# Transformer block: causal relative-position attention, then a top-2 expert layer

A Trainium2 kernel in raw Bass, and a series of changes to it. Each change is traced through the code, then its result is given.

The attention part runs 4 groups of 2 batches; a group has 4 row tiles of 8 quads of four heads, and each quad is cut into units of `HEADS_OF` heads. At build time `schedule()` places the `rel`, `av`, `rv` and output steps in slots and gives each a bank of `misc_ps`, and every engine except gpsimd, which goes quad by quad, walks the same slots in its own program order. For each unit the tensor engine makes scores in one of three `qk_ps` banks, the vector engine adds `near` and takes the minimum, the scalar engine applies the exponential, and the transposed probabilities go to `pT` for `av`. `sp` loads `qkb` and `vb` per group and carries the `rel` results through `w_slots` into `near`. Within this part, order between engines comes from counted semaphores such as `qkb_in`, `v_in`, `rel_done` and `exp_done`.

## The inputs

The reference program's inputs, by name, type and shape:

~~~text
L0_attn_x: float32 [8, 512, 128]
L0_attn_w_attn: float32 [128, 384]
L0_attn_w_proj: float32 [128, 128]
L0_attn_embk: float32 [128, 8]
L0_attn_embv: float32 [128, 8]
L0_ffn_gate_w: float32 [8, 128]
L0_ffn_gate_bias: float32 [8]
L0_ffn_w1: float32 [8, 128, 128]
L0_ffn_w3: float32 [8, 128, 128]
L0_ffn_w2: float32 [8, 128, 128]
L0_ffn_sw1: float32 [256, 128]
L0_ffn_sw3: float32 [256, 128]
L0_ffn_sw2: float32 [128, 256]
~~~

## The kernel

This version passes the check below. Parts that the changes do not touch are left out, as marked.

~~~python
from contextlib import ExitStack
import numpy as np
import concourse.bass as bass
from concourse import mybir
F32 = mybir.dt.float32
BF16 = mybir.dt.bfloat16
ALU = mybir.AluOpType
ACT = mybir.ActivationFunctionType
AX = mybir.AxisListType
P = 128
B, T, C = 8, 512, 128
H, D = 16, 8
NI = T // P
NREL = 128
TILES = B * NI
SCALE = 1.0 / np.sqrt(np.float32(D))
EPS = 1e-5
BIG = 1e30
GB = 2
G = B // GB
NH = GB * H
QUADS = NH // 4
Q_PART = [0, 0, 1, 1, 2, 0]
K_PART = [0, 1, 0, 1, 0, 2]
NPART = len(Q_PART)
KR = D * NPART
VD = D + 1
E = 8
TOPK = 2
NSH = 2
CH = 512
GI = G * NI
NQ = GI * QUADS
NEAR = 5
RSLOTS = 5
WSLOTS = 8
PROBS = 5
MINS = 32
MISC = 3
HEADS_OF = [4, 2, 1, 1]
UNITS = [(q, w) for q in range(NQ) for w in range(4 // HEADS_OF[q // QUADS % NI])]
NU = len(UNITS)
FIRST = [UNITS.index((q, 0)) for q in range(NQ)] + [NU]
def row(q):
    return q // QUADS % NI
def last(q):
    return FIRST[q + 1] - 1
def heads_before(m):
    return sum(HEADS_OF[row(q)] for q, w in UNITS[:m])
HEADS_BEFORE = [heads_before(m) for m in range(NU + 1)]
def rel_slots():
    at = []
    for q in range(NQ):
        ahead = 5 if row(q) == 0 else 6
        at.append(max(0, FIRST[q] - ahead, *at[-1:]))
    return at
REL_SLOT = rel_slots()
RVN = 4
AV_LAG = 5
RV_TAIL = (7, 8, 9, 10)
def rv_slot(e, c):
    if e + 1 < GI:
        return last(QUADS * (e + 1) + (3 if row(QUADS * (e + 1)) == 0 else 1) + c) + AV_LAG
    return NU - 1 + RV_TAIL[c]
SLOTS = rv_slot(GI - 1, RVN - 1) + 14
def schedule():
    due = []
    for q in range(NQ):
        due.append((REL_SLOT[q], 1, ("rel", q)))
        due.append((last(q) + AV_LAG, 0, ("av", q)))
    for e in range(GI):
        for c in range(RVN):
            due.append((rv_slot(e, c), 2, ("rv", e, c)))
        for n, op in enumerate((("yt", e, 0), ("yt", e, 1), ("yb", e), ("pj", e))):
            due.append((rv_slot(e, RVN - 1) + (2, 3, 5, 7)[n], 3, op))
    due.sort(key=lambda d: d[:2])
    ops = [[] for m in range(SLOTS)]
    bank, before, holder = {}, {}, [None] * MISC
    free = [0] * MISC
    late = {}
    for m in range(SLOTS):
        for item in [d for d in due if d[0] <= m]:
            slot, rank, (kind, *what) = item
            line = "post" if rank == 3 else kind
            if late.get(line) == m or (kind == "rel" and m and any(op[0] == "rel" for op in ops[m])):
                continue
            use, hold = (kind, *what), 1 if kind in ("rel", "yb") else 2
            if kind == "av":
                use, hold = ("av", what[0] // 4), (last(what[0] + 3) + AV_LAG - m + 2 if what[0] % 4 == 0 else 0)
            if kind == "rv":
                use, hold = ("rv", what[0]), (rv_slot(what[0], RVN - 1) - m + 2 if what[1] == 0 else 0)
            if use not in bank:
                n = min(range(MISC), key=lambda k: (free[k], k))
                if free[n] > m and m:
                    late[line] = m
                    continue
                bank[use] = n
                if holder[n] is not None:
                    before[use] = holder[n]
                holder[n], free[n] = use, m + hold
            ops[m].append((kind, *what))
            due.remove(item)
    assert not due
    return ops, bank, before
OPS, BANK, BEFORE = schedule()
SLOT_OF = {op: m for m in range(SLOTS) for op in OPS[m]}
REL_AT = [SLOT_OF["rel", q] for q in range(NQ)]
READ_AT = [max(REL_AT[q] + 3, FIRST[max(q - NEAR + 1, 0)]) if REL_AT[q] else 0 for q in range(NQ)]
def on_act(m):
    q, w = UNITS[m]
    return row(q) > 0 and w % 2 == 1
COPIES = {flag: [0] + [sum(on_act(n) == flag for n in range(m + 1)) for m in range(NU)] for flag in (True, False)}
def wait(engine, signal, n):
    if n > 0:
        engine.wait_ge(signal, n)
def qkv_part(nc, t, x, w_attn, w_proj, e_k, e_k127, e_k127h, e_v, e_v127, part_of_row, qk_rows, v_dram, w_slots):
    with ExitStack() as ctx:
        sb = lambda name, shape, dt: ctx.enter_context(nc.sbuf_tensor(name, shape, dt))
        sem = lambda name: ctx.enter_context(nc.semaphore(name))
        ps = lambda name, shape: ctx.enter_context(nc.psum_tensor(name, shape, F32))
        GT = GB * NI
# ... lines 122 to 175 left out
        NOUT = 2 * NPART + 1
# ... lines 177 to 179 left out
            def load_x(g):
                lot = slice(g * GT, (g + 1) * GT)
                sp.dma_start(xs[:, lot, :], x_tiles[:, lot, :]).then_inc(x_in[g], 16)
# ... lines 183 to 260 left out
            def stats(g):
                lot = slice(g * GT, (g + 1) * GT)
                act.wait_ge(xc_done, g + 1)
                wait(act, ssq_done, g)
                nc.scalar.activation(sq[:, :, :], xs[:, lot, :], ACT.Square).then_inc(sq_done, 1)
                act.wait_ge(ssq_done, g + 1)
                act.wait_ge(bias_done, 1)
                nc.scalar.activation(stat[:, 4, lot], stat[:, 2, lot], ACT.Sqrt, bias=eps[:, 0:1],
                                     scale=1.0 / C).then_inc(sd_done, 1)
            def copy_turned(g):
                h = g % 2
                wait(act, v_ready, g - 1)
                for n in range(2):
                    act.wait_ge(xT_ready, 2 * g + 1 + n)
                    nc.scalar.activation(xnT[:, h, n * 512:(n + 1) * 512], xT_ps[:, n, :], ACT.Copy).then_inc(xnT_done, 1)
# ... lines 276 to 298 left out
        def _(dve):
# ... lines 300 to 362 left out
            for g in range(G):
                if g + 1 < G:
                    stats(g + 1)
                else:
                    tables()
                split(g)
def attention_part(nc, t, x, qk_rows, v_dram, w_slots, x1_dram):
    with ExitStack() as ctx:
        sb = lambda name, shape, dt: ctx.enter_context(nc.sbuf_tensor(name, shape, dt))
        ps = lambda name, shape: ctx.enter_context(nc.psum_tensor(name, shape, F32))
        sem = lambda name: ctx.enter_context(nc.semaphore(name))
        ident, te, tv, wp, qkb, near = t["ident"], t["te"], t["tv"], t["wp"], t["qkb"], t["near"]
        vb = sb("vb", [P, 2, GB * NI, H * VD], F32)
        xr = sb("xr", [P, 2, GB, C], F32)
        relS = sb("relS", [P, RSLOTS, 2, P, 2], F32)
# ... lines 378 to 391 left out
        misc_ps = ps("misc_ps", [P, MISC, 512])
        qkb_in = [sem(f"qkb_in{n}") for n in range(QUADS)]
        v_in = [sem(f"v_in{n}") for n in range(2)]
        xr_in = [sem(f"xr_in{n}") for n in range(2)]
# ... lines 396 to 420 left out
        x_tiles = x.rearrange("b (i p) c -> p b i c", p=P)
        x1_tiles = x1_dram.rearrange("b (i p) c -> p b i c", p=P)
        def wait_copied(engine, m):
            wait(engine, pTa_done, COPIES[True][m + 1])
            wait(engine, pTv_done, COPIES[False][m + 1])
        READ = {
            "rel": lambda q: (rel_done, q + 1),
            "av": lambda n: (av_copied, n + 1),
            "rv": lambda e: (rvn_done, e + 1),
            "yt": lambda e, b: (ysum_done, GB * e + b + 1),
            "yb": lambda e: (ynT_done, e + 1),
            "pj": lambda e: (x1_done, e + 1),
        }
        def take(pe, *use):
            if use in BEFORE:
                kind, *what = BEFORE[use]
                pe.wait_ge(*READ[kind](*what))
            return misc_ps[:, BANK[use], :]
        def misc(*use):
            return misc_ps[:, BANK[use], :]
        with nc.Block() as block:
            @block.sync
            def _(sp):
                def load_qk(g, u):
                    if g:
                        sp.wait_ge(qk_ready, last(GI // G * QUADS * (g - 1) + QUADS * (NI - 1) + u) + 1)
                    b, h = divmod(4 * u, H)
                    src = qk_rows[:, :, h:h + 4, g * GB + b, :, :].rearrange("r d h k t -> (r d) h (k t)")
                    dst = qkb[0:KR, 4 * u:4 * u + 4, :, :].rearrange("p h k t -> p h (k t)")
                    sp.dma_start(dst, src).then_inc(qkb_in[u], 16)
                def load_v(g):
                    if g >= 2:
                        sp.wait_ge(av_done, NI * QUADS * (g - 1))
                    sp.dma_start(vb[:, g % 2, :, :], v_dram[:, g * GB * NI:(g + 1) * GB * NI, :]).then_inc(v_in[g % 2], 16)
                def put_rel(q):
                    k = q % WSLOTS
                    sp.wait_ge(rel_done, q + 1)
                    if q >= WSLOTS:
                        sp.wait_ge(near_in[(q - WSLOTS) % NEAR], 16 * ((q - WSLOTS) // NEAR + 1))
                    whole = w_slots[k]
                    pitch = 4 * P * 2
                    dst = bass.AP(whole.tensor, whole.offset + 2, [[pitch + 2, P], [2 * P * 2, 2], [1, 2 * P]])
                    sp.dma_start(dst, relS[:, q % RSLOTS, :, :, :].rearrange("p a j h -> p a (j h)")).then_inc(w_out[k], 16)
                def get_near(q):
                    k = q % WSLOTS
                    c = P if row(q) == 0 else 0
                    sp.wait_ge(w_out[k], 16 * (q // WSLOTS + 1))
                    if q >= NEAR:
                        sp.wait_ge(min_done, HEADS_BEFORE[FIRST[q - NEAR + 1]])
                    sp.dma_start(near[:, q % NEAR, :, 2 * P + c:4 * P, :].rearrange("p a c h -> p a (c h)"),
                                 w_slots[k][:, :, c:2 * P, :].rearrange("p a c h -> p a (c h)")
                                 ).then_inc(near_in[q % NEAR], 16)
                def load_residual(e):
                    g, i = divmod(e, NI)
                    wait(sp, x1_done, e - 1)
                    sp.dma_start(xr[:, e % 2, :, :], x_tiles[:, g * GB:(g + 1) * GB, i, :]).then_inc(xr_in[e % 2], 16)
                def store(e):
                    g, i = divmod(e, NI)
                    sp.wait_ge(x1_done, e + 1)
                    sp.dma_start(x1_tiles[:, g * GB:(g + 1) * GB, i, :], x1[:, e % 2, :, :]).then_inc(x1_out[e % 2], 16)
                for u in range(3):
                    load_qk(0, u)
                for m in range(SLOTS):
                    for q in range(NQ):
                        if READ_AT[q] == m > 0:
                            get_near(q)
                    for q in range(NQ):
                        if REL_AT[q] == m:
                            put_rel(q)
                        if REL_AT[q] == m == 0:
                            if q + 3 < QUADS:
                                load_qk(0, q + 3)
                            if q:
                                get_near(q - 1)
                    if m == 0:
                        get_near(REL_AT.count(0) - 1)
                        for u in range(REL_AT.count(0) + 2, QUADS):
                            load_qk(0, u)
                        load_v(0)
                    for q in range(NQ):
                        if m == last(q) + 1 and row(q) == NI - 1 and q // QUADS // NI + 1 < G:
                            load_qk(q // QUADS // NI + 1, q % QUADS)
                        if m == last(q) + 8 and q % (NI * QUADS) == 0 and q // QUADS // NI + 1 < G:
                            load_v(q // QUADS // NI + 1)
                    for e in range(GI):
                        if m == SLOT_OF["yt", e, 0]:
                            load_residual(e)
                        if m == SLOT_OF["pj", e] + 3:
                            store(e)
                assert SLOT_OF["pj", GI - 1] + 3 < SLOTS
                for n in range(2):
                    sp.wait_ge(x1_out[n], 16 * GI // 2)
            @block.gpsimd
            def _(pool):
                def near_probs(q):
                    e, u = divmod(q, QUADS)
                    i = row(q)
                    wait_copied(pool, last(q))
                    if u == 0 and e >= 2:
                        pool.wait_ge(rv_ready, RVN * (e - 1))
                    dst = pcT[:, e % 2, :, 4 * u:4 * u + 4].rearrange("p t h -> p h t")
                    if i == 0:
                        nc.gpsimd.tensor_copy(dst, pT[:, q % 2, :, 0:P]).then_inc(pc_done, 1)
                        return
                    near_q = q - QUADS * (e // NI + 1)
                    wait(pool, pc_done, q)
                    nc.gpsimd.affine_select(out=ptmp[:, :, :], in_=pT[:, q % 2, :, (i - 1) * P:i * P],
                                            compare_op=ALU.is_gt, fill=0.0, base=0, pattern=[[0, 4], [-1, P]],
                                            channel_multiplier=1).then_inc(ptmp_done, 1)
                    pool.wait_ge(ptmp_done, near_q + 1)
                    nc.gpsimd.tensor_tensor(dst, ptmp[:, :, :], pT[:, q % 2, :, i * P:(i + 1) * P],
                                            ALU.add).then_inc(pc_done, 1)
                for q in range(NQ):
                    near_probs(q)
            @block.tensor
            def _(pe):
                def rel(q):
                    e, u = divmod(q, QUADS)
                    i = row(q)
                    if i == 0:
                        pe.wait_ge(qkb_in[u], 16 * (e // NI + 1))
                    bank = take(pe, "rel", q)
                    for h in range(4):
                        ins = nc.tensor.matmul(bank[:, h * P:(h + 1) * P], qkb[:, 4 * u + h, 0, i * P:(i + 1) * P],
                                               te[:, :], start=True, stop=True)
                    ins.then_inc(rel_ready, 1)
                def qk(m):
                    q, w = UNITS[m]
                    i, u = row(q), q % QUADS
                    wide = (i + 1) * P
                    wait(pe, exp_done, m - 2)
                    for h in range(HEADS_OF[i]):
                        n = 4 * u + HEADS_OF[i] * w + h
                        ins = nc.tensor.matmul(qk_ps[:, m % 3, h * wide:(h + 1) * wide],
                                               qkb[:, n, 0, i * P:(i + 1) * P], qkb[:, n, 1, 0:wide],
                                               start=True, stop=True)
                    ins.then_inc(qk_ready, 1)
                def tp(m):
                    q, w = UNITS[m]
                    i = row(q)
                    if m >= 2:
                        wait_copied(pe, m - 2)
                    pe.wait_ge(exp_done, m + 1)
                    for n in range(HEADS_OF[i] * (i + 1)):
                        ins = nc.tensor.transpose(tp_ps[:, m % 2, n * P:(n + 1) * P],
                                                  prob[:, m % PROBS, n * P:(n + 1) * P], ident[:, :])
                    ins.then_inc(tp_ready, 1)
                def av(q):
                    e, u = divmod(q, QUADS)
                    g, i = divmod(e, NI)
                    b, a = divmod(u, 4)
                    if a == 0:
                        take(pe, "av", q // 4)
                    if i == 0 and u == 0:
                        pe.wait_ge(v_in[g % 2], 16 * (g // 2 + 1))
                    bank = misc("av", q // 4)
                    wait_copied(pe, last(q))
                    for j in range(i + 1):
                        for h in range(4):
                            n = 4 * a + h
                            ins = nc.tensor.matmul(bank[32 * h:32 * h + VD, a * P:(a + 1) * P],
                                                   vb[:, g % 2, b * NI + j, n * VD:(n + 1) * VD],
                                                   pT[:, q % 2, h, j * P:(j + 1) * P],
                                                   start=(a == 0 and j == 0), stop=(a == 3 and j == i),
                                                   skip_group_check=True)
                    ins.then_inc(av_done, 1)
                def rv(e, c):
                    if c == 0:
                        pe.wait_ge(pc_done, QUADS * (e + 1))
                        take(pe, "rv", e)
                    bank = misc("rv", e)
                    lot = 32 // RVN
                    for a in range(lot * c, lot * (c + 1)):
                        for tq in range(4):
                            tau = 32 * tq + a
                            ins = nc.tensor.matmul(bank[32 * tq:32 * tq + NH, a * D:(a + 1) * D], pcT[:, e % 2, tau, :],
                                                   tv[:, tau, :], start=True, stop=True)
                    ins.then_inc(rv_ready, 1)
                def yt(e, b):
                    pe.wait_ge(av_copied, GB * e + b + 1)
                    bank = take(pe, "yt", e, b)
                    for u in range(4):
                        ins = nc.tensor.transpose(bank[:, u * P:(u + 1) * P], y[:, e % 2, b, u * P:(u + 1) * P],
                                                  ident[:, :])
                    ins.then_inc(yt_ready, 1)
                def yb(e):
                    pe.wait_ge(yn_done, GB * (e + 1))
                    bank = take(pe, "yb", e)
                    for b in range(GB):
                        ins = nc.tensor.transpose(bank[:, b * P:(b + 1) * P], yn[:, b, :], ident[:, :])
                    ins.then_inc(yb_ready, 1)
                def pj(e):
                    pe.wait_ge(ynT_done, e + 1)
                    bank = take(pe, "pj", e)
                    for b in range(GB):
                        ins = nc.tensor.matmul(bank[:, b * C:(b + 1) * C], ynT[:, b, :], wp[:, :], start=True, stop=True)
                    ins.then_inc(pj_ready, 1)
                do = {"rel": rel, "av": av, "rv": rv, "yt": yt, "yb": yb, "pj": pj}
                for kind, *what in OPS[0]:
                    do[kind](*what)
                for m in range(SLOTS):
                    if m < NU:
                        qk(m)
                    if 0 <= m - 3 < NU:
                        tp(m - 3)
                    for kind, *what in OPS[m] if m else []:
                        do[kind](*what)
            @block.scalar
            def _(act):
                def rel_copy(q):
                    act.wait_ge(rel_ready, q + 1)
                    if q >= RSLOTS:
                        k = q - RSLOTS
                        act.wait_ge(w_out[k % WSLOTS], 16 * (k // WSLOTS + 1))
                    nc.scalar.activation(relS[:, q % RSLOTS, :, :, :].rearrange("p a j h -> p a h j"),
                                         misc("rel", q).rearrange("p (a h j) -> p a h j", a=2, h=2),
                                         ACT.Copy).then_inc(rel_done, 1)
                def pT_copy(m):
                    q, w = UNITS[m]
                    i = row(q)
                    n, wide = HEADS_OF[i], (i + 1) * P
                    act.wait_ge(tp_ready, m + 1)
                    wait(act, av_done, q - 1)
                    wait(act, pc_done, q - 1)
                    nc.scalar.activation(pT[:, q % 2, n * w:n * (w + 1), 0:wide],
                                         tp_ps[:, m % 2, 0:n * wide].rearrange("p (h s) -> p h s", h=n),
                                         ACT.Copy).then_inc(pTa_done, 1)
                def exp(m):
                    i = row(UNITS[m][0])
                    wide = (i + 1) * P
                    wait(act, tp_ready, m - PROBS + 1)
                    act.wait_ge(min_done, HEADS_BEFORE[m + 1])
                    for h in range(HEADS_OF[i]):
                        k = HEADS_BEFORE[m] + h
                        ins = nc.scalar.activation(prob[:, m % PROBS, h * wide:(h + 1) * wide],
                                                   qk_ps[:, m % 3, h * wide:(h + 1) * wide], ACT.Exp,
                                                   bias=nmin[:, k % MINS:k % MINS + 1], scale=-1.0)
                    ins.then_inc(exp_done, 1)
                def av_copy(n):
                    e, b = divmod(n, GB)
                    act.wait_ge(av_done, 4 * n + 4)
                    if e >= 2:
                        act.wait_ge(yt_ready, n - 2 * GB + 1)
                    nc.scalar.activation(y[:, e % 2, b, :], misc("av", n), ACT.Copy).then_inc(av_copied, 1)
                def turned_copy(e):
                    act.wait_ge(yb_ready, e + 1)
                    wait(act, pj_ready, e)
                    nc.scalar.activation(ynT[:, :, :], misc("yb", e)[:, 0:GB * P].rearrange("p (b t) -> p b t", b=GB),
                                         ACT.Copy).then_inc(ynT_done, 1)
                for kind, q in OPS[0]:
                    rel_copy(q)
                for m in range(SLOTS):
                    if 0 <= m - 4 < NU and on_act(m - 4):
                        pT_copy(m - 4)
                    if m < NU:
                        exp(m)
                    for kind, *what in OPS[m] if m else []:
                        if kind == "rel":
                            rel_copy(*what)
                        if kind == "av" and what[0] % 4 == 3:
                            av_copy(what[0] // 4)
                        if kind == "yb":
                            turned_copy(*what)
            @block.vector
            def _(dve):
                def pT_copy(m):
                    q, w = UNITS[m]
                    i = row(q)
                    n, wide = HEADS_OF[i], (i + 1) * P
                    dve.wait_ge(tp_ready, m + 1)
                    wait(dve, av_done, q - 1)
                    wait(dve, pc_done, q - 1)
                    nc.vector.tensor_copy(pT[:, q % 2, n * w:n * (w + 1), 0:wide],
                                          tp_ps[:, m % 2, 0:n * wide].rearrange("p (h s) -> p h s", h=n)
                                          ).then_inc(pTv_done, 1)
                def scores_min(m):
                    q, w = UNITS[m]
                    i = row(q)
                    wide = (i + 1) * P
                    dve.wait_ge(qk_ready, m + 1)
                    if w == 0:
                        dve.wait_ge(near_in[q % NEAR], 16 * (q // NEAR + 1))
                    for h in range(HEADS_OF[i]):
                        k = HEADS_BEFORE[m] + h
                        a, r = divmod(HEADS_OF[i] * w + h, 2)
                        scores = qk_ps[:, m % 3, h * wide:(h + 1) * wide]
                        nc.vector.tensor_tensor_reduce(out=scores, in0=scores, in1=near[:, q % NEAR, a, 4 * P - wide:4 * P, r],
                                                       scale=1.0, scalar=3e38, op0=ALU.add, op1=ALU.min,
                                                       accum_out=nmin[:, k % MINS:k % MINS + 1]).then_inc(min_done, 1)
                def near_values(e):
                    dve.wait_ge(rv_ready, RVN * (e + 1))
                    wait(dve, ysum_done, GB * e)
                    nc.vector.transpose(rvn[:, :, :].rearrange("p n d -> p d n"),
                                        misc("rv", e)[:, 0:32 * D].rearrange("p (t d) -> p d t", d=D)).then_inc(rvn_done, 1)
# ... lines 715 to 730 left out
                def residual(e):
                    dve.wait_ge(xr_in[e % 2], 16 * (e // 2 + 1))
                    dve.wait_ge(pj_ready, e + 1)
                    wait(dve, x1_out[e % 2], 16 * (e // 2))
                    nc.vector.tensor_tensor(x1[:, e % 2, :, :],
                                            misc("pj", e)[:, 0:GB * C].rearrange("p (b c) -> p b c", b=GB),
                                            xr[:, e % 2, :, :], ALU.add).then_inc(x1_done, 1)
                for m in range(SLOTS):
                    if 0 <= m - 4 < NU and not on_act(m - 4):
                        pT_copy(m - 4)
                    if m < NU:
                        scores_min(m)
                    for kind, *what in OPS[m - 1] if m else []:
                        if kind == "rv" and what[1] == RVN - 1:
                            near_values(what[0])
                        if kind == "yt":
# ... lines 747 to 749 left out
def expert_part(nc, t, x1_dram, gate_w, gate_bias, w1, w3, w2, out):
    NM = NSH + E
    with ExitStack() as ctx:
        sb = lambda name, shape, dt: ctx.enter_context(nc.sbuf_tensor(name, shape, dt))
        signals = []
        def sem(name):
            signals.append(ctx.enter_context(nc.semaphore(name)))
            return signals[-1]
        ps = lambda name, shape: ctx.enter_context(nc.psum_tensor(name, shape, F32))
        CT = CH // P
        NG = 4
        LT = TILES // NG
        TURNS = 2
        CHUNKS = TILES // CT // TURNS
        NY = E + 1
        AC = 1 + CT * E
# ... lines 766 to 794 left out
        w_in = ctx.enter_context(nc.semaphore("w2_in"))
        x1_in = [ctx.enter_context(nc.semaphore(f"x1_in{n}")) for n in range(NG)]
        order_done = ctx.enter_context(nc.semaphore("order_done"))
        sum_done = ctx.enter_context(nc.semaphore("sum2_done"))
        mean_done = ctx.enter_context(nc.semaphore("mean2_done"))
        xc_done = ctx.enter_context(nc.semaphore("xc2_done"))
        ssq_done = ctx.enter_context(nc.semaphore("ssq2_done"))
        var_done = ctx.enter_context(nc.semaphore("var2_done"))
        sd_done = ctx.enter_context(nc.semaphore("sd2_done"))
        rstd_done = ctx.enter_context(nc.semaphore("rstd2_done"))
# ... lines 805 to 819 left out
        out_done = [sem(f"out_done2{n}") for n in range(2)]
        cleared = range(min(q.num for q in signals), max(q.num for q in signals) + 1)
        def additions(k):
            return AC * (k // NY) + 1 + CT * (k % NY) if k >= 0 else 0
        def held(c):
            return (c - 1) % 2
        def scales(dve, at, j, buf):
            wait(dve, xn_done, j - 1)
            nc.vector.tensor_copy(rch[:, buf, :], rstd[:, bass.ds(at, CT)]).then_inc(rch_done, 1)
        def normalise(act, at, j, buf):
            act.wait_ge(rch_done, j + 1)
            wait(act, xT_ready, j - 1)
            for n in range(CT):
                ins = nc.scalar.activation(xn[:, buf, n:n + 1, :], xc[:, bass.ds(at + n, 1), :], ACT.Copy,
                                           scale=rch[:, buf, n:n + 1])
            ins.then_inc(xn_done, 1)
        def turn_tiles(pe, j, buf):
            pe.wait_ge(xn_done, j + 1)
            wait(pe, xnT_done, j)
            for n in range(CT):
                ins = nc.tensor.transpose(xT_ps[:, n * P:(n + 1) * P], xn[:, buf, n, :], t["ident"][:, :])
            ins.then_inc(xT_ready, 1)
        def copy_turned(act, j, buf):
            act.wait_ge(xT_ready, j + 1)
            nc.scalar.activation(xnT[:, buf, :], xT_ps[:, :], ACT.Copy).then_inc(xnT_done, 1)
        def gate_scores(pe, j, buf):
            pe.wait_ge(xnT_done, j + 1)
            wait(pe, sh_done, j)
            for n in range(CT):
                ins = nc.tensor.matmul(lg_ps[:, n * E:(n + 1) * E], xnT[:, buf, n * P:(n + 1) * P], gw[:, :],
                                       start=True, stop=True)
            ins.then_inc(lg_ready, 1)
        def exponentials(act, j):
            act.wait_ge(sh_done, j + 1)
            nc.scalar.activation(score[:, :, :], lg[:, :, :], ACT.Exp).then_inc(ex_done, 1)
        NCHAIN = 2 + 3 + 5 * TOPK + TOPK - 1 + 1
        wide = lambda r: red[:, r, :].unsqueeze(2).to_broadcast([P, CT, E])
        rows = lambda v: v[:, :].unsqueeze(1).to_broadcast([P, CT, E])
        def chained(dve, j, first):
            step = [NCHAIN * j + first]
            def then(ins):
                step[0] += 1
                ins.then_inc(chain, 1)
                dve.wait_ge(chain, step[0])
            return then
        def gates_shift(dve, j):
            then = chained(dve, j, 0)
            lgp = lg_ps[:, 0:CT * E].rearrange("p (n e) -> p n e", e=E)
            dve.wait_ge(lg_ready, j + 1)
            then(nc.vector.tensor_reduce(red[:, 0, :], lgp, AX.X, ALU.max))
            nc.vector.tensor_tensor(lg[:, :, :], lgp, wide(0), ALU.subtract).then_inc(sh_done, 1)
        def gates_softmax(dve, j):
            then = chained(dve, j, 1)
            dve.wait_ge(ex_done, j + 1)
            then(nc.vector.tensor_reduce(red[:, 1, :], score[:, :, :], AX.X, ALU.add))
            then(nc.vector.reciprocal(red[:, 2, :], red[:, 1, :]))
            then(nc.vector.tensor_tensor(score[:, :, :], score[:, :, :], wide(2), ALU.mult))
            then(nc.vector.tensor_tensor(biased[:, :, :], score[:, :, :], rows(gb), ALU.add))
        def gates_pick(dve, j, r):
            then = chained(dve, j, 5 + 6 * r)
            then(nc.vector.tensor_reduce(red[:, 3 + 2 * r, :], biased[:, :, :], AX.X, ALU.max))
            then(nc.vector.tensor_tensor(tmp[:, :, :], biased[:, :, :], wide(3 + 2 * r), ALU.is_equal))
            then(nc.vector.tensor_tensor(tmp[:, :, :], tmp[:, :, :], rows(order), ALU.mult))
            then(nc.vector.tensor_reduce(red[:, 4 + 2 * r, :], tmp[:, :, :], AX.X, ALU.max))
            then(nc.vector.tensor_tensor(pick[:, r, :, :], tmp[:, :, :], wide(4 + 2 * r), ALU.is_equal))
            if r + 1 < TOPK:
                then(nc.vector.scalar_tensor_tensor(out=biased[:, :, :], in0=pick[:, r, :, :], scalar=-BIG,
                                                    in1=biased[:, :, :], op0=ALU.mult, op1=ALU.add))
        def gates_write(dve, j, buf):
            then = chained(dve, j, NCHAIN - 1)
            then(nc.vector.tensor_tensor(tmp[:, :, :], pick[:, 0, :, :], pick[:, 1, :, :], ALU.add))
            wait(dve, acc_done, AC * j)
            nc.vector.tensor_tensor(gates[:, buf, :, :], score[:, :, :], tmp[:, :, :],
                                    ALU.mult).then_inc(gates_done, 1)
# ... lines 894 to 897 left out
            def _(sp):
                for n in range(NG):
                    lot = slice(n * LT, (n + 1) * LT)
                    sp.dma_start(x1s[:, lot, :], x1_tiles[:, lot, :]).then_inc(x1_in[n], 16)
                for dst, src in ((gw[:, :], gate_w), (gb[:, :], gate_bias), (w1_sb[:, :, :], w1), (w3_sb[:, :, :], w3),
                                 (w2_sb[:, :, :], w2)):
                    sp.dma_start(dst, src).then_inc(w_in, 16)
            @block.gpsimd
            def _(pool):
                for e in range(E):
                    ins = nc.gpsimd.memset(order[:, e:e + 1], float(E - e))
                ins.then_inc(order_done, 1)
            @block.tensor
            def _(pe):
                turn_tiles(pe, 0, held(0))
                pe.wait_ge(w_in, 16 * 5)
                gate_scores(pe, 0, held(0))
            @block.scalar
            def _(act):
                for n in range(TILES):
                    act.wait_ge(xc_done, n // LT + 1)
                    wait(act, ssq_done, n - 3)
                    nc.scalar.activation(sq[:, n % 4, :], xc[:, n, :], ACT.Square,
                                         accum_out=stat[:, 2, n:n + 1]).then_inc(ssq_done, 1)
                act.wait_ge(var_done, 1)
                nc.scalar.activation(stat[:, 4, :], stat[:, 3, :], ACT.Sqrt).then_inc(sd_done, 1)
                normalise(act, 0, 0, held(0))
                copy_turned(act, 0, held(0))
                exponentials(act, 0)
# ... lines 927 to 953 left out
        with nc.Fori(0, TURNS) as g:
            def following(c):
                return (g * CHUNKS + c + 1) * CT if c + 1 < CHUNKS else ((g + 1) % TURNS) * CHUNKS * CT
            with nc.Block() as block:
                @block.sync
                def _(sp):
                    for c in range(CHUNKS):
                        sp.wait_ge(acc_done, (c + 1) * AC)
                        sp.dma_start(out_tiles[:, bass.ds((g * CHUNKS + c) * CT, CT), :],
                                     acc[:, c % 2, :, :]).then_inc(out_done[c % 2], 16)
                    for c in range(2):
                        sp.wait_ge(out_done[c], 16 * CHUNKS // 2)
                @block.tensor
                def _(pe):
                    def hidden(c, m):
                        k = NM * c + m
                        rhs = xnT[:, held(c), :]
                        if m == 0:
                            wait(pe, xnT_done, c)
                        wait(pe, silu_done, k - 1)
                        wait(pe, hT_done, k - 1)
                        nc.tensor.matmul(h1_ps[:, k % 2, :], w1_sb[:, m, :], rhs, start=True,
                                         stop=True).then_inc(h1_ready, 1)
                        nc.tensor.matmul(h3_ps[:, k % 2, :], w3_sb[:, m, :], rhs, start=True,
                                         stop=True).then_inc(h3_ready, 1)
                    def product(c, u):
                        k = NY * c + u
                        ms = (0, 1) if u == 0 else (u + 1,)
                        pe.wait_ge(hT_done, NM * c + ms[-1] + 1)
                        wait(pe, acc_done, additions(k - 2))
                        for n in range(CT):
                            for m in ms:
                                ins = nc.tensor.matmul(y_ps[:, k % 2, n * P:(n + 1) * P],
                                                       hT[:, (NM * c + m) % 4, n * P:(n + 1) * P], w2_sb[:, m, :],
                                                       start=(m == ms[0]), stop=(m == ms[-1]))
                        ins.then_inc(y_ready, 1)
                    for c in range(CHUNKS):
                        for m in range(NM):
                            hidden(c, m)
                            if m == 0 and c:
                                product(c - 1, NY - 1)
                            if m >= 2:
# ... lines 996 to 1018 left out
                def _(dve):
                    def hidden(c, m):
                        k = NM * c + m
                        dve.wait_ge(silu_done, k + 1)
                        dve.wait_ge(h3_ready, k + 1)
                        if k >= 4:
                            cb, mb = divmod(k - 4, NM)
                            dve.wait_ge(y_ready, NY * cb + max(mb - 1, 0) + 1)
                        nc.vector.tensor_tensor(hT[:, k % 4, :], silu[:, k % 2, :], h3_ps[:, k % 2, :],
                                                ALU.mult).then_inc(hT_done, 1)
                    def add(c, u):
                        k = NY * c + u
                        dve.wait_ge(y_ready, k + 1)
                        if u == 0:
                            wait(dve, out_done[c % 2], 16 * (c // 2))
                            ys = y_ps[:, k % 2, :].rearrange("p (n c) -> p n c", c=C)
                            nc.vector.tensor_tensor(acc[:, c % 2, :, :], ys,
                                                    x1s[:, bass.ds((g * CHUNKS + c) * CT, CT), :],
                                                    ALU.add).then_inc(acc_done, 1)
                            return
                        wait(dve, gates_done, c)
                        for n in range(CT):
                            dve.wait_ge(acc_done, AC * c + 1 + (CT * (u - 2) + n + 1 if u > 1 else 0))
                            nc.vector.scalar_tensor_tensor(out=acc[:, c % 2, n, :],
                                                           in0=y_ps[:, k % 2, n * P:(n + 1) * P],
                                                           scalar=gates[:, held(c), n, u - 1:u], in1=acc[:, c % 2, n, :],
                                                           op0=ALU.mult, op1=ALU.add).then_inc(acc_done, 1)
                    for c in range(CHUNKS):
                        for m in range(NM):
                            if m == 0:
                                scales(dve, following(c), c, c % 2)
                            hidden(c, m)
                            if m == 0 and c:
                                add(c - 1, NY - 1)
                            if m >= 2:
# ... lines 1054 to 1064 left out
def block_kernel(nc, x, w_attn, w_proj, e_k, e_k127, e_k127h, e_v, e_v127, part_of_row, gate_w, gate_bias, w1, w3, w2,
                 out):
    qk_rows = nc.dram_tensor("qk_rows", [NPART, D, H, B, 2, T], BF16, kind="Internal").ap()
    w_slots = nc.dram_tensor("w_slots", [WSLOTS, P, 2, 2 * P, 2], F32, kind="Internal").ap()
    v_dram = nc.dram_tensor("v_dram", [P, TILES, H * VD], F32, kind="Internal").ap()
    x1_dram = nc.dram_tensor("x1_dram", [B, T, C], F32, kind="Internal").ap()
    with ExitStack() as ctx:
        sb = lambda name, shape, dt: ctx.enter_context(nc.sbuf_tensor(name, shape, dt))
# ... lines 1073 to 1081 left out
def kernel(**inputs):
# ... lines 1083 to 1090 left out
    arrays = {
# ... lines 1092 to 1094 left out
        "e_k": np.tile(ek[::-1].T, (len(K_PART), 1)),
        "e_k127": np.tile(ek[-1], len(K_PART))[:, None],
        "e_k127h": np.repeat(ek[-1], H)[:, None],
        "e_v": ev[turn],
        "e_v127": np.broadcast_to(np.tile(ev[-1], H), (P, C)),
# ... lines 1100 to 1108 left out
    for name, v in arrays.items():
        v = np.ascontiguousarray(v)
        feed[f"in_{name}"] = v
        args.append(nc.dram_tensor(f"in_{name}", v.shape, mybir.dt.from_np(v.dtype), kind="ExternalInput").ap())
    args.append(nc.dram_tensor("out_0", x.shape, F32, kind="ExternalOutput").ap())
    block_kernel(nc, *args)
    r = run_bass_kernel_spmd(nc, [feed], core_ids=[0])
    return r.results[0]["out_0"]
~~~

## The check

Each version is built for the chip and then run in the instruction-level simulator with its race detector on. The run must end, and the outputs must be finite and agree with the reference within bounds. A version can fail by a data race (a PSUM bank conflict among them), a semaphore race, a deadlock, NaN or inf, wrong values, a read of memory that it has not written, or a refusal by the build. The simulator fills memory that was never written with NaN and refuses most reads of bytes that still belong to an earlier tile.

## Change 1, to the kernel above

This one passes the check and is taken as given; some later changes start from it.

~~~diff
--- before.py
+++ after.py
@@ -567,11 +567,11 @@
                     ins.then_inc(tp_ready, 1)
                 def av(q):
                     e, u = divmod(q, QUADS)
-                    g, i = divmod(e, NI)
+                    g, i = e // NI, row(q)
                     b, a = divmod(u, 4)
                     if a == 0:
                         take(pe, "av", q // 4)
-                    if i == 0 and u == 0:
+                    if e % NI == 0 and u == 0:
                         pe.wait_ge(v_in[g % 2], 16 * (g // 2 + 1))
                     bank = misc("av", q // 4)
                     wait_copied(pe, last(q))
~~~

## Change 2, on top of change 1

~~~diff
--- before.py
+++ after.py
@@ -38,11 +38,11 @@
 MINS = 32
 MISC = 3
 HEADS_OF = [4, 2, 1, 1]
-UNITS = [(q, w) for q in range(NQ) for w in range(4 // HEADS_OF[q // QUADS % NI])]
+UNITS = [(q, w) for q in range(NQ) for w in range(4 // HEADS_OF[NI - 1 - q // QUADS % NI])]
 NU = len(UNITS)
 FIRST = [UNITS.index((q, 0)) for q in range(NQ)] + [NU]
 def row(q):
-    return q // QUADS % NI
+    return NI - 1 - q // QUADS % NI
 def last(q):
     return FIRST[q + 1] - 1
 def heads_before(m):
@@ -51,7 +51,7 @@
 def rel_slots():
     at = []
     for q in range(NQ):
-        ahead = 5 if row(q) == 0 else 6
+        ahead = 8 if row(q) <= 1 else 10
         at.append(max(0, FIRST[q] - ahead, *at[-1:]))
     return at
 REL_SLOT = rel_slots()
@@ -471,11 +471,11 @@
                                  w_slots[k][:, :, c:2 * P, :].rearrange("p a c h -> p a (c h)")
                                  ).then_inc(near_in[q % NEAR], 16)
                 def load_residual(e):
-                    g, i = divmod(e, NI)
+                    g, i = e // NI, row(QUADS * e)
                     wait(sp, x1_done, e - 1)
                     sp.dma_start(xr[:, e % 2, :, :], x_tiles[:, g * GB:(g + 1) * GB, i, :]).then_inc(xr_in[e % 2], 16)
                 def store(e):
-                    g, i = divmod(e, NI)
+                    g, i = e // NI, row(QUADS * e)
                     sp.wait_ge(x1_done, e + 1)
                     sp.dma_start(x1_tiles[:, g * GB:(g + 1) * GB, i, :], x1[:, e % 2, :, :]).then_inc(x1_out[e % 2], 16)
                 for u in range(3):
@@ -498,7 +498,7 @@
                             load_qk(0, u)
                         load_v(0)
                     for q in range(NQ):
-                        if m == last(q) + 1 and row(q) == NI - 1 and q // QUADS // NI + 1 < G:
+                        if m == last(q) + 1 and row(q) == 0 and q // QUADS // NI + 1 < G:
                             load_qk(q // QUADS // NI + 1, q % QUADS)
                         if m == last(q) + 8 and q % (NI * QUADS) == 0 and q // QUADS // NI + 1 < G:
                             load_v(q // QUADS // NI + 1)
@@ -522,7 +522,7 @@
                     if i == 0:
                         nc.gpsimd.tensor_copy(dst, pT[:, q % 2, :, 0:P]).then_inc(pc_done, 1)
                         return
-                    near_q = q - QUADS * (e // NI + 1)
+                    near_q = q - QUADS * (e // NI)
                     wait(pool, pc_done, q)
                     nc.gpsimd.affine_select(out=ptmp[:, :, :], in_=pT[:, q % 2, :, (i - 1) * P:i * P],
                                             compare_op=ALU.is_gt, fill=0.0, base=0, pattern=[[0, 4], [-1, P]],
@@ -537,7 +537,7 @@
                 def rel(q):
                     e, u = divmod(q, QUADS)
                     i = row(q)
-                    if i == 0:
+                    if e % NI == 0:
                         pe.wait_ge(qkb_in[u], 16 * (e // NI + 1))
                     bank = take(pe, "rel", q)
                     for h in range(4):
~~~

The rows of each group are now taken from last to first, and `rel_slots` places each `rel` up to ten slots ahead of its quad. Two things are to be checked: whether the prologue issues `load_qk(0, u)` exactly once for each `u`, and whether `sp` issues each next-group `load_qk` before the `put_rel` whose `rel` waits on that load's `qkb_in`.

Row 3 has four units per quad, so quads 0 to 3 start at units 0, 4, 8 and 12. With `ahead` at 10 their slots are 0, 0, 0 and 2, and `REL_AT.count(0)` is 3. On `sp`, `for u in range(3):` loads u = 0, 1, 2; the three `put_rel` of slot 0 bring `load_qk(0, q + 3)` for u = 3, 4, 5; then `range(REL_AT.count(0) + 2, QUADS)` starts at 5. `load_qk(0, 5)` is issued twice. Between the two, `sp` waits only on `w_out`, never on `qkb_in[5]`, and the Trainium skill's DMA page says a shared queue does not order two DMAs. The two writes of that part of `qkb` race, and the extra 16 would satisfy group 1's wait for 32.

The second place holds another fault. `load_qk(1, 0)` stands at slot `last(24) + 1` = 81, while `rel(32)` lands in slot 80, one behind `rel(31)`. `put_rel(32)` waits for the scalar copy, the copy for `rel(32)`, and `rel(32)` for `qkb_in[0]` at 32. That circle closes at slot 80; the race comes first, in slot 0.

Verdict: it fails with a data race.

Result: the version failed with a data race.

~~~text
RaceCondition: Single-core race (core 0)
WRITE(qkb) without proper synchronization with prior op WRITE(qkb) that updates qkb_in5 to 16, but this WRITE only waited on qkb_in5 >= 0. Both are SDMA packets (numbered per (queue, engine) ring, over the whole run, in the order their producers registered them): prior is packets on HWDGE queue of SP (qSPDynamicHW) engines 0,1,2,3,4,5,6,7,8,9,10,11,12,13,14,15 (#81 on engine 0); current is packets on HWDGE queue of SP (qSPDynamicHW) engines 0,1,2,3,4,5,6,7,8,9,10,11,12,13,14,15 (#84 on engine 0): same ring (engine 0), but no packet from #81 up to (not including) #84 carries DMB or WB, and a bi [cut]
[cut]
~~~

## Change 3, on top of change 1

~~~diff
--- before.py
+++ after.py
@@ -38,11 +38,12 @@
 MINS = 32
 MISC = 3
 HEADS_OF = [4, 2, 1, 1]
-UNITS = [(q, w) for q in range(NQ) for w in range(4 // HEADS_OF[q // QUADS % NI])]
+ROWS = [2, 0, 1, 3]
+UNITS = [(q, w) for q in range(NQ) for w in range(4 // HEADS_OF[ROWS[q // QUADS % NI]])]
 NU = len(UNITS)
 FIRST = [UNITS.index((q, 0)) for q in range(NQ)] + [NU]
 def row(q):
-    return q // QUADS % NI
+    return ROWS[q // QUADS % NI]
 def last(q):
     return FIRST[q + 1] - 1
 def heads_before(m):
@@ -51,8 +52,9 @@
 def rel_slots():
     at = []
     for q in range(NQ):
-        ahead = 5 if row(q) == 0 else 6
-        at.append(max(0, FIRST[q] - ahead, *at[-1:]))
+        ahead = 8 if row(q) <= 1 else 10
+        reload = last(q - QUADS) + 4 if q // QUADS % NI == 0 and q >= QUADS else 0
+        at.append(max(reload, FIRST[q] - ahead, *at[-1:]))
     return at
 REL_SLOT = rel_slots()
 RVN = 4
@@ -471,11 +473,11 @@
                                  w_slots[k][:, :, c:2 * P, :].rearrange("p a c h -> p a (c h)")
                                  ).then_inc(near_in[q % NEAR], 16)
                 def load_residual(e):
-                    g, i = divmod(e, NI)
+                    g, i = e // NI, row(QUADS * e)
                     wait(sp, x1_done, e - 1)
                     sp.dma_start(xr[:, e % 2, :, :], x_tiles[:, g * GB:(g + 1) * GB, i, :]).then_inc(xr_in[e % 2], 16)
                 def store(e):
-                    g, i = divmod(e, NI)
+                    g, i = e // NI, row(QUADS * e)
                     sp.wait_ge(x1_done, e + 1)
                     sp.dma_start(x1_tiles[:, g * GB:(g + 1) * GB, i, :], x1[:, e % 2, :, :]).then_inc(x1_out[e % 2], 16)
                 for u in range(3):
@@ -494,11 +496,11 @@
                                 get_near(q - 1)
                     if m == 0:
                         get_near(REL_AT.count(0) - 1)
-                        for u in range(REL_AT.count(0) + 2, QUADS):
+                        for u in range(REL_AT.count(0) + 3, QUADS):
                             load_qk(0, u)
                         load_v(0)
                     for q in range(NQ):
-                        if m == last(q) + 1 and row(q) == NI - 1 and q // QUADS // NI + 1 < G:
+                        if m == last(q) + 1 and q // QUADS % NI == NI - 1 and q // QUADS // NI + 1 < G:
                             load_qk(q // QUADS // NI + 1, q % QUADS)
                         if m == last(q) + 8 and q % (NI * QUADS) == 0 and q // QUADS // NI + 1 < G:
                             load_v(q // QUADS // NI + 1)
@@ -522,7 +524,7 @@
                     if i == 0:
                         nc.gpsimd.tensor_copy(dst, pT[:, q % 2, :, 0:P]).then_inc(pc_done, 1)
                         return
-                    near_q = q - QUADS * (e // NI + 1)
+                    near_q = sum(row(k) > 0 for k in range(q))
                     wait(pool, pc_done, q)
                     nc.gpsimd.affine_select(out=ptmp[:, :, :], in_=pT[:, q % 2, :, (i - 1) * P:i * P],
                                             compare_op=ALU.is_gt, fill=0.0, base=0, pattern=[[0, 4], [-1, P]],
@@ -537,7 +539,7 @@
                 def rel(q):
                     e, u = divmod(q, QUADS)
                     i = row(q)
-                    if i == 0:
+                    if e % NI == 0:
                         pe.wait_ge(qkb_in[u], 16 * (e // NI + 1))
                     bank = take(pe, "rel", q)
                     for h in range(4):
@@ -571,7 +573,7 @@
                     b, a = divmod(u, 4)
                     if a == 0:
                         take(pe, "av", q // 4)
-                    if e % NI == 0 and u == 0:
+                    if i == 0 and u == 0:
                         pe.wait_ge(v_in[g % 2], 16 * (g // 2 + 1))
                     bank = misc("av", q // 4)
                     wait_copied(pe, last(q))
~~~

Each group's rows now run in the order `ROWS = [2, 0, 1, 3]`, with longer `rel` leads, a `reload` floor, and the `v_in` wait in `av` keyed to `i == 0`. Two things are to be checked: whether `near_q` counts the earlier `affine_select` increments of `ptmp_done`, and whether `av` waits on `v_in` before its first read of each group's `vb`.

`near_probs` issues one `affine_select`, hence one increment of `ptmp_done`, for each quad with `i` above 0; row-0 quads return before it. `sum(row(k) > 0 for k in range(q))` counts exactly the earlier such quads, for example 8 at q = 16, after quads 0 to 7 of row 2 and 8 to 15 of row 0. The wait for `near_q + 1` therefore covers the quad's own select, and this place holds.

`sp` issues `load_v(0)` in slot 0, after `get_near(0)`, and its completion is told by `v_in[0]`. `ROWS` makes quads 0 to 7 row 2, so in `av` their `i` is 2, and `if i == 0 and u == 0:` is first true at q = 8.

`av(0)` passes `take` and `wait_copied(pe, last(q))`. Those signals come from the `rel` and `pT` copies, neither of which depends on `vb`. Its matmuls then read `vb[:, 0, j, ...]` for j = 0, 1, 2 while the tensor engine has waited for nothing on `v_in[0]`. Read and load are unordered: a data race.

Verdict: it fails with a data race.

Result: the version failed with a data race.

~~~text
RaceCondition: Single-core race (core 0)
READ(vb) without proper synchronization with prior op WRITE(vb) that updates v_in0 to 16, but this READ only waited on v_in0 >= 0. The prior op is SDMA packets on HWDGE queue of SP (qSPDynamicHW) engines 0,1,2,3,4,5,6,7,8,9,10,11,12,13,14,15 (#86 on engine 0).
Prior Instruction I-505 :  SP DMACopy out=[dt.float32@vb_set:[[2304, 128], [1, 1152]]] in=[dt.float32@v_dram_set:[[4608, 128], [1, 1152]]] queue=qSPDynamicHW mode=Copy oob_is_err=True cce_op=AluOpType.bypass single_packet=False ant_dge_precooked=True  update:S[v_in0]+=16
[cut]
~~~

## Change 4, on top of change 1

~~~diff
--- before.py
+++ after.py
@@ -38,11 +38,11 @@
 MINS = 32
 MISC = 3
 HEADS_OF = [4, 2, 1, 1]
-UNITS = [(q, w) for q in range(NQ) for w in range(4 // HEADS_OF[q // QUADS % NI])]
+UNITS = [(q, w) for q in range(NQ) for w in range(4 // HEADS_OF[NI - 1 - q // QUADS % NI])]
 NU = len(UNITS)
 FIRST = [UNITS.index((q, 0)) for q in range(NQ)] + [NU]
 def row(q):
-    return q // QUADS % NI
+    return NI - 1 - q // QUADS % NI
 def last(q):
     return FIRST[q + 1] - 1
 def heads_before(m):
@@ -471,11 +471,11 @@
                                  w_slots[k][:, :, c:2 * P, :].rearrange("p a c h -> p a (c h)")
                                  ).then_inc(near_in[q % NEAR], 16)
                 def load_residual(e):
-                    g, i = divmod(e, NI)
+                    g, i = e // NI, row(QUADS * e)
                     wait(sp, x1_done, e - 1)
                     sp.dma_start(xr[:, e % 2, :, :], x_tiles[:, g * GB:(g + 1) * GB, i, :]).then_inc(xr_in[e % 2], 16)
                 def store(e):
-                    g, i = divmod(e, NI)
+                    g, i = e // NI, row(QUADS * e)
                     sp.wait_ge(x1_done, e + 1)
                     sp.dma_start(x1_tiles[:, g * GB:(g + 1) * GB, i, :], x1[:, e % 2, :, :]).then_inc(x1_out[e % 2], 16)
                 for u in range(3):
@@ -494,11 +494,11 @@
                                 get_near(q - 1)
                     if m == 0:
                         get_near(REL_AT.count(0) - 1)
-                        for u in range(REL_AT.count(0) + 2, QUADS):
+                        for u in range(REL_AT.count(0) + 3, QUADS):
                             load_qk(0, u)
                         load_v(0)
                     for q in range(NQ):
-                        if m == last(q) + 1 and row(q) == NI - 1 and q // QUADS // NI + 1 < G:
+                        if m == last(q) + 1 and row(q) == 0 and q // QUADS // NI + 1 < G:
                             load_qk(q // QUADS // NI + 1, q % QUADS)
                         if m == last(q) + 8 and q % (NI * QUADS) == 0 and q // QUADS // NI + 1 < G:
                             load_v(q // QUADS // NI + 1)
@@ -522,7 +522,7 @@
                     if i == 0:
                         nc.gpsimd.tensor_copy(dst, pT[:, q % 2, :, 0:P]).then_inc(pc_done, 1)
                         return
-                    near_q = q - QUADS * (e // NI + 1)
+                    near_q = q - QUADS * (e // NI)
                     wait(pool, pc_done, q)
                     nc.gpsimd.affine_select(out=ptmp[:, :, :], in_=pT[:, q % 2, :, (i - 1) * P:i * P],
                                             compare_op=ALU.is_gt, fill=0.0, base=0, pattern=[[0, 4], [-1, P]],
@@ -537,7 +537,7 @@
                 def rel(q):
                     e, u = divmod(q, QUADS)
                     i = row(q)
-                    if i == 0:
+                    if e % NI == 0:
                         pe.wait_ge(qkb_in[u], 16 * (e // NI + 1))
                     bank = take(pe, "rel", q)
                     for h in range(4):
~~~

The rows of each group now run from last to first, with `rel` leads unchanged and the prologue's remaining `load_qk` range starting one later. Two things are to be checked: whether `sp` issues each next-group `load_qk` before the `put_rel` whose `rel` needs it, and whether `near_q` in `near_probs` equals the number of earlier increments of `ptmp_done`.

Quads 24 to 31 are row 0 with one unit each, so `last(24 + u)` is 80 + u and `load_qk(1, u)` stands at slot 81 + u. `rel(32 + u)` belongs to row 3: `FIRST` is 88 + 4u and `ahead` is 6, giving slot 82 + 4u or later, since `schedule` takes only items with `d[0] <= m`. 81 + u is below 82 + 4u for every u, and each later group adds 88 to both. The load itself waits for `qk(80 + u)`, issued in slot 80 + u; any group-1 `rel` in front of that which waits on `qkb_in`, and any group-1 `put_rel` in front of the load on `sp`, has a smaller u, so these waits form no circle. In the prologue `REL_AT.count(0)` is 2, and u = 0 to 2, 3 to 4 and 5 to 7 are each loaded once.

`ptmp_done` rises once per quad with `i` above 0. A group puts 24 such quads first and its 8 row-0 quads last. For a row above 0 in group e // NI, the earlier increments are 24 per finished group plus q - 32 * (e // NI), which is `q - QUADS * (e // NI)`. Each `tensor_tensor` waits for its own select.

Verdict: it passes the check.

Result: the version passed the check.

## Change 5, on top of change 4

~~~diff
--- before.py
+++ after.py
@@ -51,8 +51,9 @@
 def rel_slots():
     at = []
     for q in range(NQ):
-        ahead = 5 if row(q) == 0 else 6
-        at.append(max(0, FIRST[q] - ahead, *at[-1:]))
+        ahead = 8 if row(q) <= 1 else 10
+        reload = last(q - QUADS) + 4 if q // QUADS % NI == 0 and q >= QUADS else 0
+        at.append(max(reload, FIRST[q] - ahead, *at[-1:]))
     return at
 REL_SLOT = rel_slots()
 RVN = 4
@@ -471,7 +472,7 @@
                                  w_slots[k][:, :, c:2 * P, :].rearrange("p a c h -> p a (c h)")
                                  ).then_inc(near_in[q % NEAR], 16)
                 def load_residual(e):
-                    g, i = e // NI, row(QUADS * e)
+                    g, i = divmod(e, NI)
                     wait(sp, x1_done, e - 1)
                     sp.dma_start(xr[:, e % 2, :, :], x_tiles[:, g * GB:(g + 1) * GB, i, :]).then_inc(xr_in[e % 2], 16)
                 def store(e):
~~~

`rel_slots` gets longer leads and a `reload` floor at each group's first row, and `load_residual` takes `i` from `divmod(e, NI)`. Two things are to be checked: whether every next-group `rel` is slotted after the `load_qk` that refills its part of `qkb`, and whether `load_residual` fills `xr` from the same row tile that `store` writes for `e`.

`reload` for q = 32 + u is `last(24 + u) + 4`, which is 84 + u, because quads 24 to 31 are row 0 with one unit each. `load_qk(1, u)` is issued at slot `last(24 + u) + 1` = 81 + u. Every such `rel` is slotted at least three slots after its load, and later groups shift both by 88. The prologue has three `rel` in slot 0 and loads each u once. This place holds.

`store(e)` writes `x1` to row `row(QUADS * e)`, which is 3 - e % 4, and the attention result for `e` belongs to that same row. `load_residual` now takes `i` from `divmod(e, NI)`, so it reads row e % 4 of `x_tiles`. The pairs are 0 for 3, 1 for 2, 2 for 1 and 3 for 0; they never agree. `xr_in` and `x1_done` count as before, so the reads stay ordered and this line adds no hang.

`residual` adds `xr[:, e % 2, :, :]` to the projection, so all 16 steps add the input of other tokens. The stored `x1`, and the output built from it, has wrong values.

Verdict: it gives wrong values.

Result: the version gave wrong values.

~~~text
output 0 (8, 512, 128): relative error 9.491e-01 (under 2e-2 is asked for); farthest at (3, 407, 35): -10.000643730163574 for 14.002961158752441
~~~

## Change 6, to the kernel above

~~~diff
--- before.py
+++ after.py
@@ -571,7 +571,7 @@
                     b, a = divmod(u, 4)
                     if a == 0:
                         take(pe, "av", q // 4)
-                    if i == 0 and u == 0:
+                    if e % NI == 0 and u == 0:
                         pe.wait_ge(v_in[g % 2], 16 * (g // 2 + 1))
                     bank = misc("av", q // 4)
                     wait_copied(pe, last(q))
@@ -618,11 +618,12 @@
                 do = {"rel": rel, "av": av, "rv": rv, "yt": yt, "yb": yb, "pj": pj}
                 for kind, *what in OPS[0]:
                     do[kind](*what)
+                qk(0)
                 for m in range(SLOTS):
-                    if m < NU:
-                        qk(m)
                     if 0 <= m - 3 < NU:
                         tp(m - 3)
+                    if m + 1 < NU:
+                        qk(m + 1)
                     for kind, *what in OPS[m] if m else []:
                         do[kind](*what)
             @block.scalar
~~~

The tensor engine now issues `qk(m + 1)` after `tp(m - 3)` in slot `m`, with `qk(0)` before the loop, and `av` keys its `v_in` wait to `e % NI`. Two things are to be checked: whether the `exp_done` wait in `qk` still frees its `qk_ps` bank without a cycle of waits, and whether each `qk` still follows the `rel` that waits on `qkb_in`.

Slot m now issues `tp(m - 3)`, `qk(m + 1)`, then `OPS[m]`. For unit m + 1, `wait(pe, exp_done, m - 2)` asks for m - 1 increments, so `exp(m - 2)` has finished. Unit m - 2 held bank (m + 1) % 3 before, so the bank is free. `exp(m - 2)` needs the minima of `qk(m - 2)`, transposes through `tp(m - 7)`, and a `near` whose `rel` lies in an earlier slot. In front of it the scalar queue holds copies for `OPS[m - 3]` and earlier; in front of `scores_min(m - 2)` the vector queue holds work for `OPS[m - 4]` and earlier. All of that precedes `qk(m + 1)`, which follows `OPS[m - 1]`, so no circle forms.

`rel` waits on `qkb_in` in row 0. Quads 0 to 5 are in `OPS[0]`, before `qk(0)`; quads 6 and 7 are in slots 1 and 2, and `qk(6)` and `qk(7)` in slots 5 and 6. For group 1, `rel(32 + u)` sits at slot 83 + u and `qk(88 + u)` at 87 + u; later groups add 88. In `av`, `e % NI` equals the old `i`.

Verdict: it passes the check.

Result: the version passed the check.

## Change 7, on top of change 4

~~~diff
--- before.py
+++ after.py
@@ -51,8 +51,9 @@
 def rel_slots():
     at = []
     for q in range(NQ):
-        ahead = 5 if row(q) == 0 else 6
-        at.append(max(0, FIRST[q] - ahead, *at[-1:]))
+        ahead = 8 if row(q) <= 1 else 10
+        reload = last(q - QUADS) + 4 if q // QUADS % NI == 0 and q >= QUADS else 0
+        at.append(max(reload, FIRST[q] - ahead, *at[-1:]))
     return at
 REL_SLOT = rel_slots()
 RVN = 4
@@ -567,11 +568,11 @@
                     ins.then_inc(tp_ready, 1)
                 def av(q):
                     e, u = divmod(q, QUADS)
-                    g, i = e // NI, row(q)
+                    g, i = divmod(e, NI)
                     b, a = divmod(u, 4)
                     if a == 0:
                         take(pe, "av", q // 4)
-                    if e % NI == 0 and u == 0:
+                    if i == 0 and u == 0:
                         pe.wait_ge(v_in[g % 2], 16 * (g // 2 + 1))
                     bank = misc("av", q // 4)
                     wait_copied(pe, last(q))
~~~

`rel_slots` gets longer leads and a `reload` floor at each group's first row, and `av` takes `i` from `divmod(e, NI)`. Two things are to be checked: whether `i` in `av` matches the number of key tiles that `pT_copy` wrote to `pT` for `q`, and whether every next-group `rel` is slotted after the `load_qk` it waits for.

For quad q `pT_copy` writes columns 0 to `wide` of `pT[:, q % 2]`, with `wide = (i + 1) * P` and `i = row(q)`, which is 3 - e % 4 in the version it starts from. `av` now takes `i` as e % 4 and loops `for j in range(i + 1):`. At e = 0 the copy holds four key tiles and `av` sums one, so three tiles of keys are dropped. At e = 3 the copy holds one tile and `av` sums four. For q = 24, tiles 1, 2 and 3 of `pT[:, 0]` still hold probabilities of quads 22, 14 and 6, and they are multiplied by `vb` tiles beyond the causal limit. Those bytes were written and their copies waited for, so nothing races; the sums are wrong for every row.

At the second place `reload` for q = 32 + u is `last(24 + u) + 4` = 84 + u, while `load_qk(1, u)` stands at slot 81 + u; later groups add 88 to both. The `v_in` test is still true at each group's first quad. Both of these hold, so neither adds a hang or a race, and what remains is wrong attention values in the output.

Verdict: it gives wrong values.

Result: the version gave wrong values.

~~~text
output 0 (8, 512, 128): relative error 1.348e+01 (under 2e-2 is asked for); farthest at (5, 411, 51): -9641.337890625 for -0.7398909330368042
~~~
